# Mask bias preparation and layer-norm epsilon in a cross-attention kernel: host-side mask layout, per-four-tile bias schedule, and handling of fully masked rows

A Trainium2 kernel in Tile, reviewed for correctness before it was run.

## The reference

~~~python
import numpy as np
import jax
import jax.numpy as jnp
def _softmax(x, axis=-1):
    return jax.nn.softmax(x, axis=axis)
def _gelu(x):
    return jax.nn.gelu(x, approximate=True)
def _silu(x):
    return jax.nn.silu(x)
def _sigmoid(x):
    return jax.nn.sigmoid(x)
def _layernorm(x, axis=-1, eps=1e-05):
    m = jnp.mean(x, axis=axis, keepdims=True)
    v = jnp.var(x, axis=axis, keepdims=True)
    return (x - m) / jnp.sqrt(v + eps)
def _scatter_add(tgt, idx, src, axis=0):
    return tgt.at[idx].add(src)
def _segment_sum(src, seg, n):
    return jax.ops.segment_sum(src, seg, n)
kernel_name = 'mk_xattn_seq_d1_seqx_r2_da25b8'
def setup_inputs(seed: int=0):
    np.random.seed(seed)
    _w = jnp.asarray
    def _rec_inputs():
        import jax
        import jax.numpy as jnp
        _rk = jax.random.key(seed)
        x = -0.0002928 + 1 * jax.random.normal(jax.random.fold_in(_rk, 1), (4, 2048, 512), jnp.float32)
        _lenS = 2048 - jax.random.randint(jax.random.fold_in(_rk, 7), (4,), 0, max(1, 2048 // 4) + 1, jnp.int32)
        _lenS2 = 77 - jax.random.randint(jax.random.fold_in(_rk, 8), (4,), 0, max(1, 77 // 4) + 1, jnp.int32)
        _ctx_1024P = jax.random.normal(jax.random.fold_in(_rk, 11), (4, 16, 512), jnp.float32)
        _ctx_1024c = jax.random.dirichlet(jax.random.fold_in(_rk, 511), 0.3 * jnp.ones((16,), jnp.float32), (4, 77))
        _ctx_1024t = jnp.einsum('bsk,bkd->bsd', _ctx_1024c, _ctx_1024P)
        _ctx_1024t = _ctx_1024t * jax.lax.rsqrt(jnp.mean(jnp.square(_ctx_1024t)) + 1e-12) * 0.953939
        ctx_1024 = -1.39393e-06 + 0.999914 * (_ctx_1024t + 0.3 * jax.random.normal(jax.random.fold_in(_rk, 611), (4, 77, 512), jnp.float32))
        _validS = jnp.arange(2048)[None, :] < _lenS[:, None]
        _validS2 = jnp.arange(77)[None, :] < _lenS2[:, None]
        _causal = jnp.tril(jnp.ones((2048, 2048), dtype=bool))
        mask_BxSxS2_bk1 = jnp.broadcast_to(_validS2[:, None, :], (4, 2048, 77))
        return (x, ctx_1024, mask_BxSxS2_bk1)
    x, ctx_1024, mask_BxSxS2_bk1 = _rec_inputs()
    def _L0_xattn_setup():
        import jax, jax.numpy as jnp
        import numpy as np
        B, S, D, H = (2, 1024, 512, 16)
        HD = D // H
        EPS = 1e-05
        key = jax.random.key(seed)
        ks = jax.random.split(key, 9)
        q = jax.random.normal(ks[0], (B, S, D), dtype=jnp.float32)
        k = jax.random.normal(ks[1], (B, S, D), dtype=jnp.float32)
        v = jax.random.normal(ks[2], (B, S, D), dtype=jnp.float32)
        sc = 1.0 / np.sqrt(D)
        wq = jax.random.normal(ks[3], (D, D), dtype=jnp.float32) * sc
        wk = jax.random.normal(ks[4], (D, D), dtype=jnp.float32) * sc
        wv = jax.random.normal(ks[5], (D, D), dtype=jnp.float32) * sc
        wo = jax.random.normal(ks[6], (D, D), dtype=jnp.float32) * sc
        gamma = jnp.ones((D,), dtype=jnp.float32)
        beta = jnp.zeros((D,), dtype=jnp.float32)
        causal = ~jnp.tril(jnp.ones((S, S), dtype=bool))
        mask = jnp.broadcast_to(causal, (B, S, S))
        return {'q': q, 'k': k, 'v': v, 'wq': wq, 'wk': wk, 'wv': wv, 'wo': wo, 'gamma': gamma, 'beta': beta, 'mask': mask}
    _L0_xattn_all = _L0_xattn_setup()
    _L0_xattn_in = {k: v for k, v in _L0_xattn_all.items() if k in ('wq', 'wk', 'wv', 'wo', 'gamma', 'beta')}
    del _L0_xattn_all
    return {'x': x, 'ctx_1024': ctx_1024, 'mask_BxSxS2_bk1': mask_BxSxS2_bk1, 'L0_xattn_wq': _L0_xattn_in['wq'], 'L0_xattn_wk': _L0_xattn_in['wk'], 'L0_xattn_wv': _L0_xattn_in['wv'], 'L0_xattn_wo': _L0_xattn_in['wo'], 'L0_xattn_gamma': _L0_xattn_in['gamma'], 'L0_xattn_beta': _L0_xattn_in['beta']}
def reference(x, ctx_1024, mask_BxSxS2_bk1, L0_xattn_wq, L0_xattn_wk, L0_xattn_wv, L0_xattn_wo, L0_xattn_gamma, L0_xattn_beta):
    import jax
    import jax.numpy as jnp
    def _L0_xattn_ref(q, k, v, wq, wk, wv, wo, gamma, beta, mask):
        import jax, jax.numpy as jnp
        import numpy as np
        B, S, D, H = (2, 1024, 512, 16)
        HD = D // H
        EPS = 1e-05
        Bq, Lq, _ = q.shape
        Lk = k.shape[1]
        qs = (q @ wq).reshape(Bq, Lq, H, HD).transpose(0, 2, 1, 3)
        ks_ = (k @ wk).reshape(Bq, Lk, H, HD).transpose(0, 2, 1, 3)
        vs = (v @ wv).reshape(Bq, Lk, H, HD).transpose(0, 2, 1, 3)
        scores = jnp.einsum('bhqd,bhkd->bhqk', qs, ks_) / jnp.sqrt(jnp.float32(HD))
        scores = jnp.where(mask[:, None, :, :], -jnp.inf, scores)
        attn_w = jax.nn.softmax(scores, axis=-1)
        attn = jnp.einsum('bhqk,bhkd->bhqd', attn_w, vs)
        attn = attn.transpose(0, 2, 1, 3).reshape(Bq, Lq, H * HD)
        out = attn @ wo + q
        mu = jnp.mean(out, axis=-1, keepdims=True)
        var = jnp.mean((out - mu) ** 2, axis=-1, keepdims=True)
        return (out - mu) / jnp.sqrt(var + EPS) * gamma + beta
    x = _L0_xattn_ref(x, ctx_1024, ctx_1024, L0_xattn_wq, L0_xattn_wk, L0_xattn_wv, L0_xattn_wo, L0_xattn_gamma, L0_xattn_beta, mask_BxSxS2_bk1)
    return x
_drawn_inputs = setup_inputs
def setup_inputs(seed=0):
    import zlib
    import numpy as np
    out = dict(_drawn_inputs(seed))
    spreads = {'L0_xattn_gamma': (1.0, 0.2), 'L0_xattn_beta': (0.0, 0.1)}
    factors = {}
    for name, (base, spread) in spreads.items():
        noise = np.random.default_rng([zlib.crc32(name.encode()), seed]).standard_normal(out[name].shape)
        drawn = base * np.exp(spread * noise) if base else spread * noise
        out[name] = jnp.asarray(drawn.astype(out[name].dtype))
    for name, factor in factors.items():
        out[name] = (out[name] * factor).astype(out[name].dtype)
    return out
~~~

## The kernel before

This version passed the check below.

~~~python
import contextlib
from contextlib import ExitStack
import concourse.bass as bass
import concourse.tile as tile
from concourse import mybir
from concourse._compat import with_exitstack
F32 = mybir.dt.float32
F32R = mybir.dt.float32r
BF16 = mybir.dt.bfloat16
U8 = mybir.dt.uint8
AF = mybir.ActivationFunctionType
ALU = mybir.AluOpType
AX = mybir.AxisListType
PSUM = bass.MemoryType.PSUM
P = 128
D = 512
H = 16
HD = 32
NK = 77
TAIL_K = 19
NK2 = NK + TAIL_K
NP = H // 2
PW = 160
GH = 4
NG = H // GH
HEADS = [GH * g + j for j in range(GH) for g in range(NG)]
NC_D = D // P
BLK = 256
GRP = 2 * BLK
MASKED = -3.0e38
EPS = 1.0e-5
WARM = 9
NPB = 3
KSCALE = 1.0 / HD**0.5
LATE = 48
CUT = 30
PERIOD = """
Q0:1 P.3:5 e1.1:4 T0.3:3 v:7 P.9:5 t0:4 P.11:5 P.8:5 f0:8 k1:7 T1.0:3 P.5:5 Q1:1 a.1:6 T1.2:3 g:-1 e0.2:3 x1:4
r1:4 b.1:6 b.0:6 n1:4 e0.3:3 T1.3:3 O1:6 T1.1:3 e0.0:3 q1:1 f1:7 t1:4 e1.0:3 O0:6 q0:1 P.7:4 e1.3:3 r0:3 w0:8
+1:6 n0:3 P.2:4 s1:6 i:-1 P.4:4 w1:7 S0:2 k0:7 +0:6 P.10:4 j:-1 e1.2:3 V:5 P.6:4 T0.1:2 P.1:4 T0.0:2 e0.1:2 x0:4
T0.2:2 S1:2 P.0:4 s0:6 a.0:5
"""
ORDER = """
f44 g31 Q58 a24.1 P25.8s b24.0 e53.1 t52 P25.3g e54.0 T54.3 v23 x53 Q59 P25.9s q58 e54.2 r53 w44 b24.1 n53
P25.5s T55.0 e54.3 P25.11s T55.2 O48 T55.1 k47 r54 q59 n54 e55.2 t53 S56 e55.0 +48 P26.0s f47 X49 T55.3 P26.2s
e55.1 T56.0 P26.11s O49 T56.2 P26.3s i31 t54 P26.1s P26.10g e55.3 P26.5s j31 T56.1 P26.9s S57 T56.3 e56.0 r55
s49 V25 n55 e56.1 T57.0 T57.3 Q61 k46 T57.2 P26.8g a25.0 y49 e56.2 P26.7g T57.1 u49 t55 a25.1 S58 e57.2 P26.6g
s48 P27.9s P27.8g Q62 w47 P27.10g T58.0 e56.3 P27.4s P27.3g b25.0 P27.7s P26.4g y48 e57.0 x52 P27.2g r56 T58.1
P27.0s n56 Q60 q61 e57.1 P27.5s T58.3 P27.6s b25.1 e58.3 q62 P27.11g T58.2 S59 u48 x55 e57.3 t56 Q63 P27.1g
e58.2 r57 T59.0 n57 T59.1 e59.0 q60 T59.2 V26 e59.1 f46 T59.3 t57 e58.1 O50 q63 P28.4g a26.0 w46 z48 a26.1
P28.8s P28.7g b26.0 e58.0 P28.10g P28.0s z49 S60 P28.3g b26.1 e59.2 P28.2g +50 O53 P28.6g x54 r58 T60.1 w49 n58
e59.3 w48 T60.3 P28.9s T60.0 e60.3 T60.2 S61 t58 e60.1 X51 x57 P28.11s r59 T61.2 n59 e60.0 V27 P28.1s T61.0
P28.5s T61.1 e61.2 +53 O51 t59 e60.2 T61.3 P29.3g P29.11s s50 x56 S62 P29.2s a27.0 r60 u50 s51 e61.1 P29.8s O52
T62.0 P29.6s u51 b27.0 a27.1 P29.10s e61.3 T62.1 P29.9s P29.0g y51 b27.1 n60 e61.0 V28 +52 T62.2 r61 S63 T62.3
P29.4g a28.0 t60 a28.1 n61 X55 e62.1 b28.0 O55 P29.5a s52 e62.2 t61 u52 X54 e62.3 P29.7g b28.1 P30.2s P30.3g z51
X57 P30.8s P29.1g P30.4a T63.2 P30.1s O54 y52 P30.6s e62.0 T63.3 P30.11s T63.0 P30.0s e63.3 y50 w51 O57 r62 z50
P30.10s P30.7a T63.1 n62 w50 s53 e63.0 s54 V29 x59 P30.9a P30.5g z52 e63.1 t62 u53 O56 a29.1 y53 U62.5g U62.9s
U62.10a h63.0 U62.8s s55 m63.0 e63.2 x58 b29.1 w52 V30 z53 a29.0 h63.1 w53 U62.3a y55 s57 m63.1 U62.4a X59 b29.0
u55 a30.1 t63 a30.0 O59 U62.0a x61 y57 U63.6g U63.4s U62.11a y54 U62.1s U63.1a b30.0 u54 U62.6s O58 +56 U63.11s
U63.9a U63.10g b30.1 U63.5a U63.7g x60 z55 U63.3g z54 w55 O61 U63.0s s56 u57 U63.2s +58 U63.8g U62.7s z57 U62.2s
s58 u56 O60 x63 w54 +61 u58 s59 s61 u59 W63 +60 u61 x62 s60 W62 c63 w57 y59 X63 c62 d63 u60 d62 O63 y61 y58 z61
y60 X62 y56 z60 O62 z58 w60 w61 z56 w58 s63 z59 s62 u63 w59 w56 y63 u62 y62 z63 z62 w63 w62
"""
@with_exitstack
def xattn_layernorm(
    ctx: ExitStack,
    tc: tile.TileContext,
    x: bass.AP,
    xT: bass.AP,
    xT0: bass.AP,
    ctxT: bass.AP,
    mask: bass.AP,
    wq: bass.AP,
    wk: bass.AP,
    wv: bass.AP,
    wo: bass.AP,
    gamma: bass.AP,
    beta: bass.AP,
    out: bass.AP,
):
    nc = tc.nc
    NB = mask.shape[0]
    TPB = mask.shape[2]
    NT = NB * TPB
    NBLK = NT // 2
    ctx.enter_context(tc.manual_schedule())
    const = ctx.enter_context(tc.tile_pool(name="const", bufs=1))
    sb = ctx.enter_context(tc.tile_pool(name="sb", bufs=2))
    ps = ctx.enter_context(tc.tile_pool(name="ps", bufs=8, space=PSUM))
    def bank(name):
        return ps.tile([P, 512], F32, tag="mm", name=name)
    const.tile([P, 96], F32, name="pad")
    wqh = const.tile([P, NC_D, D], F32R, name="wqh")
    wql = const.tile([P, NC_D, D], F32R, name="wql")
    woh = const.tile([P, NC_D, D], F32R, name="woh")
    wol = const.tile([P, NC_D, D], F32R, name="wol")
    kct = const.tile([P, NG, NB, NK2], F32, name="kct")
    vsb = const.tile([NK2, NB, D], F32, name="vsb")
    gam = const.tile([P, D], F32, name="gam")
    bet = const.tile([P, D], F32, name="bet")
    small = const.tile([P, 128], F32, name="small")
    ident = const.tile([P, D // 2], F32, name="ident")
    warm = ident.bitcast(BF16)
    ident = ident[:, :P]
    mhalf, mneg, gates = small[:, 0:2], small[:, 2:4], small[:, 4:5]
    pbuf = [const.tile([P, NP, PW], F32, name=f"pbuf{i}") for i in range(NPB)]
    vm = small[:NK2, 64:128].rearrange("p (a r) -> p a r", a=2)
    stage_a = sb.tile([P, 2, NC_D, D], F32, tag="PT", name="stage_a")
    stage_b = sb.tile([P, 2, NC_D, D], F32, tag="PT", name="stage_b")
    ctx_f = sb.tile([P, NC_D, NB, NK2], F32, tag="B", name="ctx_f")
    ctx_h = sb.tile([P, NC_D, NB, NK2], F32R, tag="B", name="ctx_h")
    wvh = [sb.tile([P, D], F32R, tag="o", bufs=8, name=f"wvh{c}") for c in range(NC_D)]
    wv2 = [sb.tile([P, 2, D], F32R, tag=t, name=f"wvl{t}") for t in ("AH", "AL")]
    wvl = [wv2[c // 2][:, c % 2] for c in range(NC_D)]
    ctx_2 = [sb.tile([P, 2, NB, NK2], F32R, tag=t, name=f"ctx_l{t}") for t in ("AH", "AL")]
    ctx_s = [[ctx_h[:, c], ctx_2[c // 2][:, c % 2]] for c in range(NC_D)]
    def wview(w, c):
        return w[c * P : (c + 1) * P, :]
    def split(hi, lo, src):
        nc.scalar.copy(hi, src)
        nc.vector.tensor_tensor(lo, src, hi.bitcast(F32), ALU.subtract)
    def keys_of(h):
        return slice(TAIL_K, NK2) if h % 2 == 0 else slice(0, NK)
    fx, gx, qd, qp, bat, pts = {}, {}, {}, {}, {}, {}
    scs, nmax, sums, bts, at, pas = {}, {}, {}, {}, {}, {}
    od, pos, mvs, rns, vd, ris = {}, {}, {}, {}, {}, {}
    def load_xT(g, c):
        fx[g, c] = sb.tile([P, 2, GRP], F32, tag="xtf", name=f"xtf_{g}_{c}")
        nc.sync.dma_start(fx[g, c], xT[g, :, c : c + 2])
    def cast_xT(g, c):
        if g not in gx:
            gx[g] = [sb.tile([P, NC_D, GRP], F32R, tag=t, name=f"{t}_{g}") for t in ("xth", "xtl")]
        nc.scalar.copy(gx[g][0][:, c : c + 2], fx[g, c])
    def split_xT(g, c):
        h, l = (a[:, c : c + 2] for a in gx[g])
        nc.gpsimd.tensor_tensor(l, fx.pop((g, c)), h.bitcast(F32), ALU.subtract)
    def q_rows(pq, m, g, rs):
        h, l = gx[g]
        n = 0
        for c in range(NC_D):
            for w, r in ((wqh, h), (wqh, l), (wql, h)):
                nc.tensor.matmul(pq, w[:, c, m * P : (m + 1) * P], r[:, c, rs], start=(n == 0), stop=(n == 11))
                n += 1
    def q_visit(g, m):
        if g not in qd:
            qd[g] = sb.tile([P, NG, GRP], F32, tag="q", name=f"q_{g}")
        pq = qp[g, m] = bank(f"pq_{g}_{m}")
        if g:
            q_rows(pq, m, g, slice(0, GRP))
        else:
            for i in range(2):
                q_rows(pq[:, i * BLK : (i + 1) * BLK], m + i, 0, slice(BLK, GRP))
    def q_evac(g, m):
        pq = qp.pop((g, m))
        if g:
            nc.vector.tensor_copy(qd[g][:, m, :], pq)
        else:
            nc.vector.tensor_copy(qd[0][:, m : m + 2, BLK:], pq.rearrange("p (m r) -> p m r", m=2))
    def keys_part(pks, m, cs):
        for c in cs:
            n = 0
            for w, i in ((woh, 0), (woh, 1), (wol, 0)):
                nc.tensor.matmul(
                    pks[m][:, : NB * (NK + 1)],
                    w[:, c, m * P : (m + 1) * P],
                    ctx_s[c][i][:, :, : NK + 1],
                    start=(c == 0 and n == 0),
                    stop=(c == NC_D - 1 and n == 2),
                )
                n += 1
    def keys_evac(pks, m):
        for i, eng in ((m, nc.scalar), (m + 1, nc.vector)):
            pk = pks[i][:, : NB * (NK + 1)].rearrange("p (b k) -> p b k", b=NB)[:, :, :NK]
            for dst, src in ((kct[:, i, :, TAIL_K:], pk), (kct[:, i, :, :TAIL_K], pk[:, :, NK - TAIL_K :])):
                if eng is nc.scalar:
                    eng.activation(dst, src, AF.Copy, scale=KSCALE)
                else:
                    eng.tensor_scalar(dst, src, KSCALE, None, ALU.mult)
    def value_rows():
        vi = sb.tile([NK2, 2, 32], F32, tag="o", bufs=8, name="vi")
        for q0 in range(0, NK2, 32):
            for a, (z0, z1) in enumerate(((NK, NK2), (NK - TAIL_K, NK))):
                nc.vector.memset(vi[q0 : q0 + 32, a], 1.0)
                lo, hi = max(z0, q0), min(z1, q0 + 32)
                if lo < hi:
                    nc.vector.memset(vi[q0 : q0 + 32, a, lo - q0 : hi - q0], 0.0)
        nc.vector.transpose(vm, vi)
    def values(b):
        pv = bank(f"pv_{b}")
        n = 0
        for c in range(NC_D):
            for i, v in ((0, wvh), (0, wvl), (1, wvh)):
                nc.tensor.matmul(pv[:NK2, :], ctx_s[c][i][:, b, :], v[c], start=(n == 0), stop=(n == 11))
                n += 1
        vd[b] = pv
    def values_evac(b):
        pv = vd.pop(b)[:NK2].rearrange("p (q a d) -> p q a d", a=2, d=HD)
        for a in range(2):
            nc.vector.tensor_scalar(
                vsb[:, b].rearrange("p (q a d) -> p q a d", a=2, d=HD)[:, :, a], pv[:, :, a], vm[:, a, 0:1], None, ALU.mult
            )
    def load_wv():
        for c in range(NC_D):
            nc.sync.dma_start(stage_b[:, 0, c], wview(wv, c))
            nc.gpsimd.dma_start(wvh[c], wview(wv, c))
    def gate(src):
        nc.gpsimd.tensor_copy(gates, src)
    def split_wv():
        for c in range(NC_D):
            nc.vector.tensor_tensor(wvl[c], stage_b[:, 0, c], wvh[c].bitcast(F32), ALU.subtract)
    def load_wo():
        for c in range(NC_D):
            nc.sync.dma_start(stage_b[:, 1, c], wview(wo, c))
        nc.gpsimd.dma_start(woh, wo.rearrange("(c p) e -> p c e", p=P))
        nc.sync.dma_start(gam, gamma.to_broadcast((P, D)))
        nc.sync.dma_start(bet, beta.to_broadcast((P, D)))
    def split_wo(c):
        nc.vector.tensor_tensor(wol[:, c], stage_b[:, 1, c], woh[:, c].bitcast(F32), ALU.subtract)
    def load_mask(b):
        m8 = sb.tile([P, TPB, NK], U8, tag="m8", bufs=1, name=f"m8_{b}")
        nc.sync.dma_start(m8, mask[b])
        mb = sb.tile([P, TPB, NK2], BF16, tag="mb", name=f"mb_{b}")
        nz = sb.tile([P, TPB], F32, tag="nz", name=f"nz_{b}")
        bat[b] = (mb, nz, m8)
    def mask_bias(b, ts=slice(0, TPB)):
        mb, nz, m8 = bat[b]
        nc.vector.tensor_scalar(mb[:, ts, TAIL_K:], m8[:, ts], MASKED, None, ALU.mult)
        nc.vector.tensor_copy(mb[:, ts, :TAIL_K], mb[:, ts, NK:])
    def mask_nan(b):
        mb, nz, m8 = bat[b]
        nc.vector.tensor_reduce(nz, m8, AX.X, ALU.min)
        nc.vector.tensor_scalar(nz, nz, 3.0e38, 10.0, ALU.mult, ALU.mult)
        nc.vector.tensor_scalar(nz, nz, 0.0, EPS, ALU.mult, ALU.add)
    def scores(t):
        qs = qd[t // 4]
        rs = slice((t % 4) * P, (t % 4) * P + P)
        nmax[t] = sb.tile([P, H], F32, tag="nm", bufs=3, name=f"nm_{t}")
        sums[t] = sb.tile([P, H], F32, tag="sum", bufs=3, name=f"sum_{t}")
        sc = scs[t] = [bank(f"sc_{t}_{j}") for j in range(GH)]
        for g in range(NG):
            for j in range(GH):
                q = slice(HD * j, HD * (j + 1))
                nc.tensor.matmul(
                    sc[j][:, g * NK : (g + 1) * NK],
                    qs[q, g, rs],
                    kct[q, g, t // TPB, keys_of(j)],
                    start=True,
                    stop=True,
                )
    def maxima(t, lo, hi):
        pb = pbuf[t % NPB]
        mb = bat[t // TPB][0]
        nm = nmax[t]
        for h in HEADS[lo:hi]:
            g, j = divmod(h, GH)
            nc.vector.tensor_tensor_reduce(
                pb[:, h // 2, (h % 2) * NK : (h % 2 + 1) * NK],
                scs[t][j][:, g * NK : (g + 1) * NK],
                mb[:, t % TPB, keys_of(h)],
                -1.0,
                3.0e38,
                ALU.add,
                ALU.min,
                accum_out=nm[:, h : h + 1],
            )
    def exps(t, lo, hi):
        pb = pbuf[t % NPB]
        for h in HEADS[lo:hi]:
            nc.scalar.activation(
                pb[:, h // 2, (h % 2) * NK : (h % 2 + 1) * NK],
                pb[:, h // 2, (h % 2) * NK : (h % 2 + 1) * NK],
                AF.Exp,
                bias=nmax[t][:, h : h + 1],
                scale=-1.0,
                accum_out=sums[t][:, h : h + 1],
            )
    def recip(t):
        ris[t] = sb.tile([P, H], F32, tag="ri", bufs=3, name=f"ri_{t}")
        nc.vector.reciprocal(ris[t], sums[t])
    def normalise(t):
        pv = pbuf[t % NPB][:, :, : 2 * NK].rearrange("p q (a k) -> p q a k", a=2)
        rv = ris[t].rearrange("p (q a) -> p q a", a=2)[:, :, :, None]
        nc.gpsimd.tensor_tensor(pv, pv, rv.to_broadcast((P, NP, 2, NK)), ALU.mult)
    def half_view(ap, r):
        return ap.rearrange("p (g r a) -> p g r a", r=2, a=2)[:, :, r]
    def recip_half(t, r):
        if t not in ris:
            ris[t] = sb.tile([P, H], F32, tag="ri", bufs=3, name=f"ri_{t}")
        nc.vector.reciprocal(half_view(ris[t], r), half_view(sums[t], r))
    def normalise_half(t, r):
        pv = pbuf[t % NPB].rearrange("p (g r) w -> p g r w", r=2)[:, :, r, : 2 * NK]
        pv = pv.rearrange("p g (a k) -> p g a k", a=2)
        rv = half_view(ris[t], r)[:, :, :, None]
        nc.gpsimd.tensor_tensor(pv, pv, rv.to_broadcast((P, NG, 2, NK)), ALU.mult)
    def transp(t):
        b, tt = divmod(t, 2)
        if b not in bts:
            bts[b] = sb.tile([P, 5, 2 * NP * 32], F32, tag="B", name=f"B_{b}")
        if b < NBLK - 1:
            bt = bts[b].rearrange("p c (q t r) -> p c q t r", q=NP, t=2)[:, :, :, tt, :]
        else:
            bt = bts[b].rearrange("p c (t q r) -> p c q t r", q=NP, t=2)[:, :, :, tt, :]
        nc.vector.transpose(
            bt.rearrange("p c q r -> p q c r"),
            pbuf[t % NPB].rearrange("p q (c r) -> p q c r", c=5),
        )
    def regroup_part(b, n, queue, cols=slice(0, 2 * NP * 32)):
        if b not in pts:
            pts[b] = sb.tile([P, 4, 2, 2 * NP * 32], F32, tag="PT", name=f"PT_{b}")
        c, i = divmod(n, 4)
        bt = bts[b][32 * i : 32 * i + 32, :, cols]
        src = bt[:, 2:3].to_broadcast((32, 2, cols.stop - cols.start)) if c == 2 else bt[:, c : c + 4 : 3]
        queue.dma_start(pts[b][32 * c : 32 * c + 32, i, :, cols], src)
    def regroup_tile(t, n, queue):
        tt = t % 2
        regroup_part(t // 2, n, queue, slice(tt * NP * 32, (tt + 1) * NP * 32))
    def av(b):
        pt = pts[b].rearrange("p i a (q t r) -> p i a q t r", q=NP, t=2)
        for i in range(2):
            pas[b, i] = bank(f"pa_{b}_{i}")
        for g in range(NG):
            for j in range(GH):
                h = g * GH + j
                nc.tensor.matmul(
                    pas[b, g // 2][HD * j : HD * (j + 1), (g % 2) * BLK : (g % 2 + 1) * BLK],
                    vsb[:, 2 * b // TPB, HD * h : HD * (h + 1)],
                    pt[:NK2, :, h % 2, h // 2].rearrange("p i t r -> p t i r"),
                    start=True,
                    stop=True,
                )
    def av_tile(t):
        b, tt = divmod(t, 2)
        pt = pts[b].rearrange("p i a (t q r) -> p i a t q r", q=NP, t=2)
        pas[b, tt] = bank(f"pa_{b}_{tt}")
        for g in range(NG):
            for j in range(GH):
                h = g * GH + j
                nc.tensor.matmul(
                    pas[b, tt][HD * j : HD * (j + 1), g * P : (g + 1) * P],
                    vsb[:, t // TPB, HD * h : HD * (h + 1)],
                    pt[:NK2, :, h % 2, tt, h // 2],
                    start=True,
                    stop=True,
                )
    def at_part(b, k, i, by_tile):
        if by_tile:
            return at[b][k][:, :, i * P : (i + 1) * P], pas[b, i].rearrange("p (m r) -> p m r", m=NG)
        return at[b][k][:, 2 * i : 2 * i + 2], pas[b, i].rearrange("p (m r) -> p m r", m=2)
    def av_hi(b, i, by_tile=False):
        if b not in at:
            at[b] = [sb.tile([P, NG, BLK], F32R, tag=t, name=f"{t}_{b}") for t in ("AH", "AL")]
        nc.scalar.copy(*at_part(b, 0, i, by_tile))
    def av_lo(b, i, by_tile=False):
        hv, pv = at_part(b, 0, i, by_tile)
        nc.vector.tensor_tensor(at_part(b, 1, i, by_tile)[0], pv, hv.bitcast(F32), ALU.subtract)
    def load_x(t):
        od[t] = sb.tile([P, D], F32, tag="o", bufs=8, name=f"o_{t}")
        nc.sync.dma_start(od[t], x[t * P : (t + 1) * P, :])
    def resid(t):
        pos[t] = bank(f"po_{t}")
        nc.tensor.matmul(pos[t], ident, od[t], start=True, stop=False)
    def o_proj(t):
        b, tt = divmod(t, 2)
        rs = slice(tt * P, tt * P + P)
        ah, al = at[b]
        first = t not in pos
        if first:
            pos[t] = bank(f"po_{t}")
        for c in range(NC_D):
            for n, (a, w) in enumerate(((ah, woh), (ah, wol), (al, woh))):
                nc.tensor.matmul(
                    pos[t],
                    a[:, c, rs],
                    w[:, c, :],
                    start=(first and c == 0 and n == 0),
                    stop=(c == NC_D - 1 and n == 2),
                )
    def residual(t):
        nc.vector.tensor_tensor(od[t], pos.pop(t), od[t], ALU.add)
    def moments(t):
        b, tt = divmod(t, 2)
        st = sb.tile([P, 6], F32, tag="st", bufs=3, name=f"st_{t}")
        nc.vector.bn_stats(st, od[t])
        if b not in mvs:
            mvs[b] = sb.tile([P, 2, 2], F32, tag="mv", bufs=3, name=f"mv_{b}")
        nc.vector.bn_aggr(mvs[b][:, tt, :], st)
    def rsqrt(b):
        rn = rns[b] = sb.tile([P, 2, 2], F32, tag="rn", bufs=3, name=f"rn_{b}")
        mv = mvs[b]
        k = (2 * b) % TPB
        nc.gpsimd.tensor_tensor(rn[:, 0, :], mv[:, :, 1], bat[2 * b // TPB][1][:, k : k + 2], ALU.add)
        nc.gpsimd.tensor_tensor(rn[:, 0, :], rn[:, 0, :], mhalf, ALU.pow)
        nc.gpsimd.tensor_tensor(rn[:, 1, :], mv[:, :, 0], rn[:, 0, :], ALU.mult)
        nc.gpsimd.tensor_tensor(rn[:, 1, :], rn[:, 1, :], mneg, ALU.mult)
    def scale(t):
        o = od[t]
        tt = t % 2
        rn = rns[t // 2]
        nc.scalar.activation(o, o, AF.Identity, bias=rn[:, 1, tt : tt + 1], scale=rn[:, 0, tt : tt + 1])
    def affine(t):
        o = od[t]
        nc.gpsimd.tensor_tensor(o, o, gam, ALU.mult)
        nc.gpsimd.tensor_tensor(o, o, bet, ALU.add)
    def store(t):
        nc.sync.dma_start(out[t * P : (t + 1) * P, :], od.pop(t))
    def moments_one(t):
        st = sb.tile([P, 6], F32, tag="st", bufs=3, name=f"st_{t}")
        nc.vector.bn_stats(st, pos.get(t, od[t]))
        mvs[t, 1] = sb.tile([P, 4], F32, tag="mvt", bufs=64 - LATE, name=f"mvt_{t}")
        nc.vector.bn_aggr(mvs[t, 1][:, :2], st)
    def rsqrt_one(t):
        mv = mvs[t, 1]
        k = t % TPB
        nc.gpsimd.tensor_tensor(mv[:, 2:3], mv[:, 1:2], bat[t // TPB][1][:, k : k + 1], ALU.add)
        nc.gpsimd.tensor_tensor(mv[:, 2:3], mv[:, 2:3], mhalf[:, :1], ALU.pow)
    def centre(t):
        nc.vector.scalar_tensor_tensor(od[t], pos.pop(t, od[t]), mvs[t, 1][:, 0:1], gam, ALU.subtract, ALU.mult)
    def finish(t):
        nc.vector.scalar_tensor_tensor(od[t], od[t], mvs[t, 1][:, 2:3], bet, ALU.mult, ALU.add)
    nc.vector.memset(warm, 0.0)
    nc.gpsimd.memset(mhalf, -0.5)
    nc.gpsimd.memset(mneg, -1.0)
    for pb in pbuf:
        nc.gpsimd.memset(pb[:, :, 2 * NK :], 0.0)
    pw = bank("pw")
    for i in range(WARM):
        nc.tensor.matmul(pw, warm[:, :P], warm, start=True, stop=True)
    for c in range(0, NC_D, 2):
        fx[0, c] = sb.tile([P, 2, GRP], F32, tag="xtf", name=f"xtf_0_{c}")
    gx[0] = [sb.tile([P, NC_D, GRP], F32R, tag=t, name=f"{t}_0") for t in ("xth", "xtl")]
    qd[0] = sb.tile([P, NG, GRP], F32, tag="q", name="q_0")
    x0h, x0l = (a[:, :, :BLK] for a in gx[0])
    f0 = {c: fx[0, c].rearrange("p c r -> p (c r)").rearrange("p (h c r) -> p h c r", h=2, c=2) for c in (0, 2)}
    for c in range(0, NC_D, 2):
        nc.sync.dma_start(f0[c][:, 0], xT0[0, :, c : c + 2])
        nc.sync.dma_start(stage_a[:, 0, c], wview(wq, c))
        nc.sync.dma_start(stage_a[:, 0, c + 1], wview(wq, c + 1))
    for c in range(0, NC_D, 2):
        nc.sync.dma_start(ctx_f[:, c : c + 2], ctxT[:, c : c + 2])
    for c in range(NC_D):
        nc.sync.dma_start(stage_a[:, 1, c], wview(wk, c))
    load_mask(0)
    for c in range(0, NC_D, 2):
        nc.sync.dma_start(f0[c][:, 1], xT0[1, :, c : c + 2])
    value_rows()
    pq0 = [bank(f"pq_0_{m}") for m in range(NG)]
    for c in range(NC_D):
        split(x0h[:, c], x0l[:, c], f0[c // 2 * 2][:, 0, c % 2])
        split(wqh[:, c], wql[:, c], stage_a[:, 0, c])
        for m in range(NG):
            for n, (w, r) in enumerate(((wqh, x0h), (wqh, x0l), (wql, x0h))):
                nc.tensor.matmul(
                    pq0[m][:, :BLK],
                    w[:, c, m * P : (m + 1) * P],
                    r[:, c, :],
                    start=(c == 0 and n == 0),
                    stop=(c == NC_D - 1 and n == 2),
                )
    for c in range(NC_D):
        split(ctx_s[c][0], ctx_s[c][1], ctx_f[:, c])
        split(woh[:, c], wol[:, c], stage_a[:, 1, c])
    for m in range(0, NG, 2):
        nc.scalar.copy(qd[0][:, m, :BLK], pq0[m][:, :BLK])
        nc.vector.tensor_copy(qd[0][:, m + 1, :BLK], pq0[m + 1][:, :BLK])
    pks = [bank(f"pk_{m}") for m in range(NG)]
    for c in range(NC_D):
        for m in range(NG):
            keys_part(pks, m, (c,))
    for c in range(0, NC_D, 2):
        split(*(a[:, c : c + 2, BLK:] for a in gx[0]), f0[c][:, 1])
    q_visit(0, 0)
    mask_bias(0, slice(0, 1))
    gate(stage_a[:, 1, NC_D - 1, D - 1 :])
    load_wv()
    for m in range(0, NG, 2):
        keys_evac(pks, m)
    for c in range(0, NC_D, 2):
        fx[1, c] = stage_a[:, 0, c : c + 2]
        nc.sync.dma_start(fx[1, c], xT[1, :, c : c + 2])
    for c in range(0, NC_D, 2):
        load_xT(2, c)
    q_evac(0, 0)
    tile_ops = {
        "S": scores, "r": recip, "n": normalise, "t": transp, "W": av_tile, "x": load_x, "X": resid, "O": o_proj,
        "+": residual, "u": rsqrt_one, "y": centre, "z": finish, "k": scale, "f": affine, "w": store,
    }
    tile_parts = {"T": maxima, "e": exps}
    visits = {"Q": q_visit, "q": q_evac}
    inputs = {"g": load_xT, "i": cast_xT, "j": split_xT}
    q4, by = H // 4, {"s": nc.sync, "a": nc.scalar, "g": nc.gpsimd}
    def do(op, k, part=0, queue="s"):
        if op in tile_ops:
            tile_ops[op](k)
        elif op in tile_parts:
            tile_parts[op](k, q4 * part, q4 * part + q4)
        elif op == "s":
            (moments_one if k >= LATE else moments)(k)
        elif op in "hm":
            (recip_half if op == "h" else normalise_half)(k, part)
        elif op in visits:
            visits[op](*divmod(k, 4))
        elif op in inputs:
            inputs[op](k // 2, k % 2 * 2)
        elif op == "P":
            regroup_part(k, part, by[queue])
        elif op == "U":
            regroup_tile(k, part, by[queue])
        elif op == "V":
            av(k)
        elif op == "v":
            rsqrt(k)
        elif op in "ab":
            (av_hi if op == "a" else av_lo)(k, part)
        else:
            (av_hi if op == "c" else av_lo)(k // 2, k % 2, True)
    def idents():
        nc.gpsimd.memset(ident, 0.0)
        nc.gpsimd.affine_select(ident, ident, [[-1, P]], ALU.not_equal, 1.0, base=0, channel_multiplier=1)
    extra = {
        (2, "S1"): [(q_visit, 0, 2), (load_wo,), (idents,)],
        (3, "T0.3"): [(mask_bias, 0, slice(1, 2))],
        (3, "T1.1"): [(q_evac, 0, 2), (split_wv,), (mask_bias, 0, slice(2, TPB))],
        (3, "S1"): [(values, 0), (values, 1)],
        (4, "T1.1"): [(values_evac, 0), (values_evac, 1), (split_wo, 0), (split_wo, 1)],
        (4, "S1"): [(values, 2), (values, 3)],
        (5, "T1.1"): [(values_evac, 2), (values_evac, 3), (split_wo, 2), (split_wo, 3), (mask_nan, 0)],
    }
    half = TPB // 2
    for m in range(1, NB):
        p = 2 + m * half
        extra[p - 3, "S0"] = [(load_mask, m)]
        extra[p - 2, "T1.1"] = [(mask_bias, m, slice(0, half))]
        extra[p - 1, "T1.1"] = [(mask_bias, m, slice(half, TPB)), (mask_nan, m)]
    first = {"Q": 4, "q": 4, "g": 6, "i": 2, "j": 2}
    for p in range(CUT):
        for word in PERIOD.split():
            name, lag = word.split(":")
            op, (i, part) = name[0], (name[1:] + ".").split(".")[:2]
            k = p - int(lag)
            if i:
                k = 2 * k + int(i)
            if k >= first.get(op, 0):
                do(op, k, int(part or 0))
            for f, *args in extra.get((p, name), ()):
                f(*args)
    for word in ORDER.split():
        op, (k, part) = word[0], (word[1:] + ".").split(".")[:2]
        queue = part[-1:] if part[-1:].isalpha() else ""
        do(op, int(k), int(part[: len(part) - len(queue)] or 0), queue or "s")
def kernel(
    x,
    ctx_1024,
    mask_BxSxS2_bk1,
    L0_xattn_wq,
    L0_xattn_wk,
    L0_xattn_wv,
    L0_xattn_wo,
    L0_xattn_gamma,
    L0_xattn_beta,
):
    import numpy as np
    import concourse.bacc as bacc
    from concourse.bass_utils import run_bass_kernel_spmd
    x = np.asarray(x)
    c = np.asarray(ctx_1024)
    mk = np.asarray(mask_BxSxS2_bk1)
    B, S, Dm = x.shape
    NKc = c.shape[1]
    N = B * S
    xf = np.ascontiguousarray(x.reshape(N, Dm))
    arrays = {
        "x": xf,
        "xT": np.ascontiguousarray(xf.reshape(N // GRP, GRP, Dm // P, P).transpose(0, 3, 2, 1)),
        "xT0": np.ascontiguousarray(xf[:GRP].reshape(2, BLK, Dm // P, P).transpose(0, 3, 2, 1)),
        "ctxT": np.ascontiguousarray(
            np.concatenate([c, c[:, NK - TAIL_K :]], 1).reshape(B, NK2, Dm // P, P).transpose(3, 2, 0, 1)
        ),
        "mask": np.ascontiguousarray(mk.reshape(B, S // P, P, NKc).transpose(0, 2, 1, 3)),
        "wq": np.ascontiguousarray(L0_xattn_wq),
        "wk": np.ascontiguousarray(L0_xattn_wk),
        "wv": np.ascontiguousarray(L0_xattn_wv),
        "wo": np.ascontiguousarray(L0_xattn_wo),
        "gamma": np.ascontiguousarray(L0_xattn_gamma).reshape(1, Dm),
        "beta": np.ascontiguousarray(L0_xattn_beta).reshape(1, Dm),
    }
    nc = bacc.Bacc("TRN2", target_bir_lowering=False, num_devices=1, dynamic_dma_scratch_size=8192)
    args = [
        nc.dram_tensor(n, a.shape, mybir.dt.from_np(a.dtype), kind="ExternalInput").ap() for n, a in arrays.items()
    ]
    o = nc.dram_tensor("out", (N, Dm), F32, kind="ExternalOutput").ap()
    with tile.TileContext(nc, schedule_with_timeline_sim=True) as tc:
        xattn_layernorm(tc, *args, o)
    r = run_bass_kernel_spmd(nc, [arrays], core_ids=[0])
    return r.results[0]["out"].reshape(B, S, Dm)
~~~

## The change

The change takes mask work off VectorE. The host now lays out each mask row as the last 19 keys followed by all 77, so one `tensor_scalar` builds the whole 96-wide bias for four tiles and the copy of the tail goes away. The bias becomes minus infinity by a second multiply of 10, so a fully masked row turns into NaN through the softmax itself, as in the reference. The separate `mask_nan` pass and its `nz` tile are therefore dropped, and the layer norm adds a constant `eps` held in `small`.

~~~diff
--- before.py
+++ after.py
@@ -101,9 +101,9 @@
     small = const.tile([P, 128], F32, name="small")
     ident = const.tile([P, D // 2], F32, name="ident")
     warm = ident.bitcast(BF16)
     ident = ident[:, :P]
-    mhalf, mneg, gates = small[:, 0:2], small[:, 2:4], small[:, 4:5]
+    mhalf, mneg, gates, eps = small[:, 0:2], small[:, 2:4], small[:, 4:5], small[:, 6:8]
     pbuf = [const.tile([P, NP, PW], F32, name=f"pbuf{i}") for i in range(NPB)]
     vm = small[:NK2, 64:128].rearrange("p (a r) -> p a r", a=2)
     stage_a = sb.tile([P, 2, NC_D, D], F32, tag="PT", name="stage_a")
     stage_b = sb.tile([P, 2, NC_D, D], F32, tag="PT", name="stage_b")
@@ -216,22 +216,16 @@
         nc.sync.dma_start(bet, beta.to_broadcast((P, D)))
     def split_wo(c):
         nc.vector.tensor_tensor(wol[:, c], stage_b[:, 1, c], woh[:, c].bitcast(F32), ALU.subtract)
     def load_mask(b):
-        m8 = sb.tile([P, TPB, NK], U8, tag="m8", bufs=1, name=f"m8_{b}")
+        m8 = sb.tile([P, TPB, NK2], U8, tag="m8", bufs=1, name=f"m8_{b}")
         nc.sync.dma_start(m8, mask[b])
         mb = sb.tile([P, TPB, NK2], BF16, tag="mb", name=f"mb_{b}")
-        nz = sb.tile([P, TPB], F32, tag="nz", name=f"nz_{b}")
-        bat[b] = (mb, nz, m8)
-    def mask_bias(b, ts=slice(0, TPB)):
-        mb, nz, m8 = bat[b]
-        nc.vector.tensor_scalar(mb[:, ts, TAIL_K:], m8[:, ts], MASKED, None, ALU.mult)
-        nc.vector.tensor_copy(mb[:, ts, :TAIL_K], mb[:, ts, NK:])
-    def mask_nan(b):
-        mb, nz, m8 = bat[b]
-        nc.vector.tensor_reduce(nz, m8, AX.X, ALU.min)
-        nc.vector.tensor_scalar(nz, nz, 3.0e38, 10.0, ALU.mult, ALU.mult)
-        nc.vector.tensor_scalar(nz, nz, 0.0, EPS, ALU.mult, ALU.add)
+        bat[b] = (mb, m8)
+    def mask_bias(b, t0, n=4):
+        mb, m8 = bat[b]
+        ts = slice(t0, t0 + n)
+        nc.vector.tensor_scalar(mb[:, ts], m8[:, ts], MASKED, 10.0, ALU.mult, ALU.mult)
     def scores(t):
         qs = qd[t // 4]
         rs = slice((t % 4) * P, (t % 4) * P + P)
         nmax[t] = sb.tile([P, H], F32, tag="nm", bufs=3, name=f"nm_{t}")
@@ -386,10 +380,9 @@
         nc.vector.bn_aggr(mvs[b][:, tt, :], st)
     def rsqrt(b):
         rn = rns[b] = sb.tile([P, 2, 2], F32, tag="rn", bufs=3, name=f"rn_{b}")
         mv = mvs[b]
-        k = (2 * b) % TPB
-        nc.gpsimd.tensor_tensor(rn[:, 0, :], mv[:, :, 1], bat[2 * b // TPB][1][:, k : k + 2], ALU.add)
+        nc.gpsimd.tensor_tensor(rn[:, 0, :], mv[:, :, 1], eps, ALU.add)
         nc.gpsimd.tensor_tensor(rn[:, 0, :], rn[:, 0, :], mhalf, ALU.pow)
         nc.gpsimd.tensor_tensor(rn[:, 1, :], mv[:, :, 0], rn[:, 0, :], ALU.mult)
         nc.gpsimd.tensor_tensor(rn[:, 1, :], rn[:, 1, :], mneg, ALU.mult)
     def scale(t):
@@ -409,18 +402,18 @@
         mvs[t, 1] = sb.tile([P, 4], F32, tag="mvt", bufs=64 - LATE, name=f"mvt_{t}")
         nc.vector.bn_aggr(mvs[t, 1][:, :2], st)
     def rsqrt_one(t):
         mv = mvs[t, 1]
-        k = t % TPB
-        nc.gpsimd.tensor_tensor(mv[:, 2:3], mv[:, 1:2], bat[t // TPB][1][:, k : k + 1], ALU.add)
+        nc.gpsimd.tensor_tensor(mv[:, 2:3], mv[:, 1:2], eps[:, :1], ALU.add)
         nc.gpsimd.tensor_tensor(mv[:, 2:3], mv[:, 2:3], mhalf[:, :1], ALU.pow)
     def centre(t):
         nc.vector.scalar_tensor_tensor(od[t], pos.pop(t, od[t]), mvs[t, 1][:, 0:1], gam, ALU.subtract, ALU.mult)
     def finish(t):
         nc.vector.scalar_tensor_tensor(od[t], od[t], mvs[t, 1][:, 2:3], bet, ALU.mult, ALU.add)
     nc.vector.memset(warm, 0.0)
     nc.gpsimd.memset(mhalf, -0.5)
     nc.gpsimd.memset(mneg, -1.0)
+    nc.gpsimd.memset(eps, EPS)
     for pb in pbuf:
         nc.gpsimd.memset(pb[:, :, 2 * NK :], 0.0)
     pw = bank("pw")
     for i in range(WARM):
@@ -468,9 +461,9 @@
             keys_part(pks, m, (c,))
     for c in range(0, NC_D, 2):
         split(*(a[:, c : c + 2, BLK:] for a in gx[0]), f0[c][:, 1])
     q_visit(0, 0)
-    mask_bias(0, slice(0, 1))
+    mask_bias(0, 0, 1)
     gate(stage_a[:, 1, NC_D - 1, D - 1 :])
     load_wv()
     for m in range(0, NG, 2):
         keys_evac(pks, m)
@@ -517,21 +510,19 @@
         nc.gpsimd.memset(ident, 0.0)
         nc.gpsimd.affine_select(ident, ident, [[-1, P]], ALU.not_equal, 1.0, base=0, channel_multiplier=1)
     extra = {
         (2, "S1"): [(q_visit, 0, 2), (load_wo,), (idents,)],
-        (3, "T0.3"): [(mask_bias, 0, slice(1, 2))],
-        (3, "T1.1"): [(q_evac, 0, 2), (split_wv,), (mask_bias, 0, slice(2, TPB))],
+        (3, "T0.3"): [(mask_bias, 0, 1, 3)],
+        (3, "T1.1"): [(q_evac, 0, 2), (split_wv,)],
         (3, "S1"): [(values, 0), (values, 1)],
         (4, "T1.1"): [(values_evac, 0), (values_evac, 1), (split_wo, 0), (split_wo, 1)],
         (4, "S1"): [(values, 2), (values, 3)],
-        (5, "T1.1"): [(values_evac, 2), (values_evac, 3), (split_wo, 2), (split_wo, 3), (mask_nan, 0)],
+        (5, "T1.1"): [(values_evac, 2), (values_evac, 3), (split_wo, 2), (split_wo, 3)],
     }
-    half = TPB // 2
     for m in range(1, NB):
-        p = 2 + m * half
-        extra[p - 3, "S0"] = [(load_mask, m)]
-        extra[p - 2, "T1.1"] = [(mask_bias, m, slice(0, half))]
-        extra[p - 1, "T1.1"] = [(mask_bias, m, slice(half, TPB)), (mask_nan, m)]
+        extra[TPB // 2 * m, "S0"] = [(load_mask, m)]
+    for k in range(1, NT // 4):
+        extra.setdefault((min(2 * k + 1, CUT - 1), "T1.1"), []).append((mask_bias, *divmod(4 * k, TPB)))
     first = {"Q": 4, "q": 4, "g": 6, "i": 2, "j": 2}
     for p in range(CUT):
         for word in PERIOD.split():
             name, lag = word.split(":")
@@ -574,9 +565,11 @@
         "xT0": np.ascontiguousarray(xf[:GRP].reshape(2, BLK, Dm // P, P).transpose(0, 3, 2, 1)),
         "ctxT": np.ascontiguousarray(
             np.concatenate([c, c[:, NK - TAIL_K :]], 1).reshape(B, NK2, Dm // P, P).transpose(3, 2, 0, 1)
         ),
-        "mask": np.ascontiguousarray(mk.reshape(B, S // P, P, NKc).transpose(0, 2, 1, 3)),
+        "mask": np.ascontiguousarray(
+            np.concatenate([mk[..., NK - TAIL_K :], mk], 2).reshape(B, S // P, P, NK2).transpose(0, 2, 1, 3)
+        ),
         "wq": np.ascontiguousarray(L0_xattn_wq),
         "wk": np.ascontiguousarray(L0_xattn_wk),
         "wv": np.ascontiguousarray(L0_xattn_wv),
         "wo": np.ascontiguousarray(L0_xattn_wo),
~~~

## The check

The check is the build for the chip, then a run in the instruction-level simulator with its race detector on. The run must end, and the outputs must be finite and agree with the reference within bounds. The ways it can end:

A. it passes
B. a data race: two accesses to the same memory (SBUF, PSUM or DRAM) that nothing orders, a PSUM bank conflict among them
C. a semaphore race: a wait that different increments can meet, or an increment or clear that is not ordered with a wait and can change what the wait sees
D. deadlock or hang: instructions wait on each other for ever, whether the build finds the cycle, the simulator stops, or the run times out
E. NaN or inf turns up in an output or on the way
F. wrong values: finite, but they differ from the reference by more than the check allows
G. a read of memory that was never written or still holds another tile's data, or an access out of bounds
H. the build refuses the kernel: no space, an operand or instruction that the hardware rules do not allow, or a check of the builder such as low-precision accumulation
I. the chip stops the program with an error

## The review, before the run

**Mask layout.** The host concatenates `mk[..., NK - TAIL_K :]` and `mk` on axis 2, giving 19 + 77 = 96 = `NK2`. The old code put keys 0..76 at `TAIL_K:` and copied columns 77..95 (keys 58..76) to `:TAIL_K`. The new row has the same order, and it matches `kct` and `keys_of`. `mask.shape[0]` and `mask.shape[2]` still give NB = 4 and TPB = 16. The dtype is unchanged.

**Bias written before it is read.** Tile 0 is written before the loop. Tiles 1–3 are written after `T0.3` of period 3, ahead of `T1.0`, which is the first use of tile 1. For k = 1..15, tiles 4k..4k+3 are written at period min(2k+1, 29) after `T1.1`.
- The first maxima of tile 4k come from `T0.1:2`, at period 2k+2, so they are one period later.
- Tiles 56–63 (k = 14, 15) are both written in period 29. `T56.*` and later maxima occur in `ORDER`.
- `setdefault(...).append` keeps the existing lists at (3, `T1.1`) and (5, `T1.1`). Every tile 0..63 is covered once.

**Single `m8` buffer.** `load_mask(m)` runs at period 8m after `S0`. The last bias of batch m−1 is k = 4m−1, at period 8m−1. The first bias of batch m is at period 8m+1. The reload follows every reader in program order, and nothing the readers need comes after it on the sync queue. There is no cycle.

**Two `mb` buffers.** `mb_2` is first written at period 17, and tile 15's last maxima are at period 10. `mb_3` is first written at period 25, and tile 31's last maxima are at period 18. Both are safe.

**`eps`.** `small[:, 6:8]` overlaps neither `mhalf`, `mneg`, `gates` (column 4) nor `vm` (64:128). It is set by GpSimd and read only by GpSimd, on the same partitions, like `mhalf`. The shapes are [P, 2] in `rsqrt` and [P, 1] in `rsqrt_one`. The value equals the old `nz` for any row that is not fully masked. No reader of the old `bat[..][1]` slot remains except `mask_bias`, which unpacks `(mb, m8)`.

**Space.** `m8` grows from 1232 to 1536 bytes and `nz` frees 128. The const pool is 68,480 bytes and `sb` about 152,416, so roughly 220,900 in total. With 224 KiB active and an 8 KiB scratch, 221,184 are usable. It fits by under 300 bytes, less any small builder reservation.

**Least trusted place.** `MASKED, 10.0, ALU.mult, ALU.mult` overflows fp32, so `mb` holds −inf at masked keys and −0 elsewhere.
- In `maxima`, −(s − inf) = +inf. The minimum starts at 3.0e38 and still picks the smallest finite value, so `nmax` is finite.
- In `exps`, the argument is −inf plus a finite bias. The skill page "ScalarE: Activation LUTs" gives exp(−inf) = 0, so the sum counts only unmasked keys.
- The infinities in `pbuf` are overwritten in place by the exponentials before `normalise` or `transp` reads them. No product 0·inf arises unless a row is wholly masked.
- A wholly masked row gives sum 0, reciprocal inf, and 0·inf = NaN, as in the reference. The earlier version passed with finite outputs, so such rows are not in these inputs.

The remaining risk is a simulator that objects to any infinite intermediate. The old `MASKED` stayed finite on ordinary rows, so the previous pass does not settle this. The stated check asks only for finite outputs.

PSUM use, matmul flags, and the order of the other work are unchanged.

A 0.62, B 0.02, C 0.01, D 0.02, E 0.23, F 0.03, G 0.02, H 0.04, I 0.01

Forecast: A

## The result

The version produced NaN or inf.

~~~text
NonfiniteError: mb_0_128 has 9472 nonfinite elements, 96.1038961038961%
~~~

## The repair

A later version passed the same check. Against the failing version:

~~~diff
--- before.py
+++ after.py
@@ -27,7 +27,7 @@
 NC_D = D // P
 BLK = 256
 GRP = 2 * BLK
-MASKED = -3.0e38
+MASKED = -3.38e38
 EPS = 1.0e-5
 WARM = 9
 NPB = 3
@@ -224,7 +224,7 @@
     def mask_bias(b, t0, n=4):
         mb, m8 = bat[b]
         ts = slice(t0, t0 + n)
-        nc.vector.tensor_scalar(mb[:, ts], m8[:, ts], MASKED, 10.0, ALU.mult, ALU.mult)
+        nc.vector.tensor_scalar(mb[:, ts], m8[:, ts], MASKED, None, ALU.mult)
     def scores(t):
         qs = qd[t // 4]
         rs = slice((t % 4) * P, (t % 4) * P + P)
~~~

## Which parts matter

Each of these was run through the same check:

- only the part of the repair at lines 30 to 30 (from `MASKED = -3.0e38`) of the failing version: produced NaN or inf, as before
- only the part of the repair at lines 227 to 227 (from `nc.vector.tensor_scalar(mb[:, ts], m8[:, ts], MASKED, 10.0, ALU.mult, `) of the failing version: passed the check

## Why

**Fault.** The line is `nc.vector.tensor_scalar(mb[:, ts], m8[:, ts], MASKED, 10.0, ALU.mult, ALU.mult)` with `MASKED = -3.0e38`. A masked key has `m8` = 1, so the two multiplies give −3.0e38 · 10 = −3.0e39. The largest fp32 is about 3.403e38, so the value becomes −inf and is stored as −inf in the bf16 tile `mb`. An unmasked key gives −0.

This is the ordinary case, not a corner. The reference fills with −inf where the mask is true, and the mask is `_validS2`, true for 58 to 77 of the 77 keys. Most entries of every row are therefore masked.

**The message in numbers.** 96.1038961 % is 74/77, and 9472 is 128 · 74, so the operand had 128 · 77 = 9856 elements. That is the shape of `mb[:, t % TPB, keys_of(h)]`, read by `tensor_tensor_reduce` in `maxima`. It means batch 0 has 74 masked keys.

The write in `mask_bias` does not fit. One tile is 128 · 96 = 12288 elements. With the tail (keys 58 to 76) stored twice it would hold 74 + 16 = 90 infinities per partition, 11520 in all. The error thus fits a check on an instruction's input. In code order the first such read is tile 0 in period 2, at `T0.1`. The message names no instruction, so that place is inferred.

**Repair.** The runs of parts decide.
- Dropping the second multiply (`MASKED, None, ALU.mult`) passed alone, with `MASKED` still −3.0e38.
- Changing `MASKED` to −3.38e38 alone failed as before, since −3.38e38 · 10 also overflows.

Dropping that multiply cures the fault rather than hiding it: no infinity is made in `mb`. A masked entry stays near −3.0e38, `maxima` turns it into about +3.0e38, and the `Exp` argument is hugely negative, so its probability is 0. Rows with at least one open key get the same weights.

The `MASKED` line is not needed for the check. By arithmetic it matters only for a wholly masked row, where `maxima` compares the negated bias with its seed `3.0e38`. Rounded to nearest, −3.0e38 in bf16 is about −3.004e38, just beyond the seed. The row then gives exponentials of 0, sum 0 and NaN, as the reference does. If the bias landed short of the seed, every exponential would be about 1 and the row would come out finite. −3.38e38 rounds to about −3.376e38, which is finite in bf16 and well clear of the seed.

The host mask layout, the four-tile schedule, the wider `m8` and the constant `eps` are all kept in passing versions and have nothing to do with the failure.

**Not settled.** No run shows a wholly masked row. No run shows whether the failing version's final outputs would have been right with the non-finite check off.

## On a chip

Probably only the checker objects. If VectorE treats infinities by the IEEE rules, then for a row with an open key `nmax` is finite and the argument of `Exp` is −inf, which the Trainium skill's page "ScalarE: Activation LUTs" records as giving 0 (measured), so the weights should come out right. How VectorE carries infinities through the add and the min is supported by nothing shown, and no chip run is shown.

## The review in hindsight

The review found the right line and worked out its value: "overflows fp32, so `mb` holds −inf at masked keys". It also wrote "The remaining risk is a simulator that objects to any infinite intermediate" and gave E 0.23, then forecast A. It named the cause and chose another letter.

The step that went wrong is "The stated check asks only for finite outputs." It took the finiteness test to stop at the outputs, although case E covers an inf "on the way" as well. Once the overflow was established, the question left about this line was whether an intermediate is inspected. The review had already conceded that "the previous pass does not settle this", because the old bias stayed finite.

It also did not count how common the infinity is. `mask_BxSxS2_bk1` is `_validS2` broadcast and the reference masks where it is true, so at least 58 of 77 keys per row are masked. In the old code the overflow appeared only in `mask_nan`, and only for a wholly masked row. The change moved it to the main path of every tile, which the diff shows before any run.

The checks of layout, order and space are consistent with the later passing version, which kept them all.

## What to carry to other kernels

When a change makes a mask bias larger, multiply the constants out and compare the product with the largest finite value of the compute and storage dtypes. An infinity that `exp` would turn into 0 can still stop a checked run, because an instruction's input may be tested, not only the output. In a row with at least one open key, a finite bias so far below every score that `exp` underflows gives the same zero weights; a wholly masked row has to be worked out separately. If a min or max seed has a similar size, compare the bias after rounding to its storage dtype with that seed.
